# A change to a kernel

A Trainium2 kernel in raw Bass. Each change is traced through the code before it is run; then its result is given, and at the end why.

## The inputs

From the reference program:

~~~python
kernel_name = 'mk_prb_d1_jaxref_r8_0ba156'
~~~

The reference program's inputs, by name, type and shape:

~~~text
L0_attn_X: float32 [2, 1024, 256]
L0_attn_W_in: float32 [256, 768]
L0_attn_b_in: float32 [768]
L0_attn_W_out: float32 [256, 256]
L0_attn_b_out: float32 [256]
L0_attn_gamma: float32 [256]
L0_attn_beta: float32 [256]
L0_ffn_gate_w: float32 [16, 256]
L0_ffn_w_gate: float32 [16, 256, 176]
L0_ffn_w_up: float32 [16, 256, 176]
L0_ffn_w_down: float32 [16, 176, 256]
L0_ffn_sw_gate: float32 [256, 352]
L0_ffn_sw_up: float32 [256, 352]
L0_ffn_sw_down: float32 [352, 256]
~~~

## The kernel

This version passes the check below. Parts that the changes do not touch are left out, as marked.

~~~python
from contextlib import ExitStack
import concourse.bass as bass
from concourse import mybir
P = 128
TOKENS, D, BATCH = 2048, 256, 2
TILES = TOKENS // P
G = 4
GROUPS = TILES // G
GROUPS_B = GROUPS // BATCH
TILES_B = TILES // BATCH
DC = D // P
ROT = D // 2
HALF = ROT // 2
E, TOP, CAP = 16, 4, 128
I = 176
I2 = I - P
UP2 = 64
GU = 2 * P + UP2 + I2
KVR = 2 * D + E
IS = 352
SC = [P, P, IS - 2 * P]
ROW = D + E
SLOT_A, SLOT_B = 8, 16
EPS = 1e-5
WARM_UP = 7
GAP_PAIR = (0, 4, 0)
MIX_BANK = (6, 7, 6, 7, 6, 7, 6, 7, 4, 5, 0, 1, 2, 3, 4, 5)
MIX_FIRST = ((), (0, 1), (2,), (3,))
MIX_LAST = ((4,), (5,), (6,), (7,))
MIX_CHUNK = ((8, 9), (10, 11), (12, 13, 14, 15))
F32 = mybir.dt.float32
F32R = mybir.dt.float32r
F16 = mybir.dt.float16
I32 = mybir.dt.int32
U32 = mybir.dt.uint32
ALU = mybir.AluOpType
ACT = mybir.ActivationFunctionType
AX = mybir.AxisListType
C_ID = 0
C_TRI = C_ID + P
C_EXP = C_TRI + P
C_ASEL = C_EXP + E
C_I16 = C_ASEL + SLOT_A
C_TOK = C_I16 + E
C_SPARE = C_TOK + TILES
C_ROW = C_SPARE + 1
C_ALL = C_ROW + 2
def layer(nc, x, w_in, bias, wq_t, w_out, gb, w_gu, w_dn, sw_g, sw_u, sw_d,
          trig, consts, out):
    ctx = ExitStack()
    with ctx:
        def sb(name, shape, dt=F32):
            return ctx.enter_context(nc.sbuf_tensor(name, shape, dt))
        def sem(name):
            return ctx.enter_context(nc.semaphore(name))
        def sems(name, n):
            return [sem(f"{name}{i}") for i in range(n)]
        rows = nc.dram_tensor("rows", (TOKENS + CAP, ROW), F32, kind="Internal").ap()
        ysum = nc.dram_tensor("ysum", (TOKENS + CAP, D), F32, kind="Internal").ap()
        cst = sb("cst", [P, C_ALL])
        x_all = sb("x_all", [P, TILES, D])
        wi = sb("wi", [P, DC, 3 * D + E])
        wqt = sb("wqt", [P, DC, D])
        wo = sb("wo", [P, DC, D])
        sh = x_all
        gt = wi[:, :, 3 * D:3 * D + E]
        bias_row = sb("bias_row", [1, 4 * D])
        bin_row, bout_row = bias_row[:, 0:3 * D], bias_row[:, 3 * D:4 * D]
        gb_cols = sb("gb_cols", [P, 2 * DC])
        gam, bet = gb_cols[:, 0:DC], gb_cols[:, DC:2 * DC]
        trg = sb("trg", [P, TILES_B, D])
        ones3 = sb("ones3", [1, 4])
        bet3 = sb("bet3", [P, DC, 3])
        wkvr_s = sb("wkvr_s", [P, DC, 2, KVR], F32R)
        wkv_s, gt_s = wkvr_s[:, :, :, 0:2 * D], wkvr_s[:, :, :, 2 * D:KVR]
        swg_s, swu_s = sb("swg_s", [P, DC, 2, IS], F32R), sb("swu_s", [P, DC, 2, IS], F32R)
        swd_s = sb("swd_s", [P, 3, 2, D], F32R)
        b3h, b3u = sb("b3h", [3, 2 * D], F32R), sb("b3u", [3, 2 * D])
        b3 = sb("b3", [3, KVR], F32R)
        st6 = sb("st6", [P, G, 6])
        mv = sb("mv", [P, TILES, 2])
        rstd, s2 = sb("rstd", [P, TILES]), sb("s2", [P, TILES])
        lt = sb("lt", [P, 4, TILES])
        mhalf = sb("mhalf", [P, TILES])
        ihi = sb("ihi", [P, TILES], F32R)
        i3 = sb("i3", [P, TILES, 3])
        xn = sb("xn", [P, G, D])
        hl = sb("hl", [P, G, 2, DC, P], F32R)
        xt_all = sb("xt_all", [P, TILES, 2, DC, P], F32R)
        ib, ib_all = sb("ib", [3, G, P], F32R), sb("ib_all", [3, TILES, P], F32R)
        kv = sb("kv", [P, 2, KVR])
        junk = sb("junk", [P, 2, D])
        nrm = sb("nrm", [P, G, 2])
        wtok, wprod = sb("wtok", [P, G]), sb("wprod", [P, G])
        ph = sb("ph", [P, G, D + ROT])
        rot = sb("rot", [P, 2, ROT])
        acc = sb("acc", [P, BATCH, D + ROT])
        one_col = sb("one_col", [P, 1])
        ab = sb("ab", [1, BATCH, D + ROT])
        aq, af, arow = sb("aq", [1, BATCH, HALF]), sb("af", [1, BATCH, HALF]), sb("arow", [1, BATCH, D])
        acol = sb("acol", [P, BATCH * DC])
        aw = sb("aw", [P, BATCH, DC, D])
        bq3 = sb("bq3", [P, DC, 3])
        m_s = wkv_s.rearrange("p b h (c n) -> p b c h n", n=D)
        c3h, c3u, c3 = (r.rearrange("k (b n) -> k b n", b=BATCH) for r in (b3h[:, :], b3u[:, :], b3[:, 0:2 * D]))
        lg = sb("lg", [P, TILES, E])
        mx, ix = sb("mx", [P, G, 8]), sb("ix", [P, G, 8], U32)
        top1, ixf = sb("top1", [P, TILES]), sb("ixf", [P, TILES, TOP], F16)
        eq = sb("eq", [P, TILES, E, TOP], F16)
        ex, em = sb("ex", [P, TILES, E]), sb("em", [P, TILES, E])
        mask16 = sb("mask16", [P, TILES, E], F16)
        tri16, one16, exp16 = sb("tri16", [P, P], F16), sb("one16", [P, P], F16), sb("exp16", [P, E], F16)
        zsum, esum, einv = sb("zsum", [P, TILES]), sb("esum", [P, TILES]), sb("einv", [P, TILES])
        wd = sb("wd", [P, TILES, E])
        rank = sb("rank", [P, TILES, E])
        rank_i = sb("rank_i", [P, TILES, E], I32)
        ra_i, rb_i = sb("ra_i", [P, TILES, E], I32), sb("rb_i", [P, TILES, E], I32)
        ra, rb = sb("ra", [P, TILES, E], F16), sb("rb", [P, TILES, E], F16)
        iota_b, iota_k = sb("iota_b", [P, SLOT_B, E], F16), sb("iota_k", [P, E, TOP], F16)
        tok16 = sb("tok16", [P, TILES], F16)
        onehots = x_all[:, :, :].rearrange("p t d -> p (t d)").bitcast(F16)
        n_a, n_b = TILES * E * SLOT_A, TILES * E * SLOT_B
        oa = onehots[:, 0:n_a].rearrange("p (t a e) -> p t a e", t=TILES, e=E)
        oat = onehots[:, n_a:2 * n_a].rearrange("p (t a e) -> p t a e", t=TILES, e=E)
        ob = onehots[:, 2 * n_a:2 * n_a + n_b].rearrange("p (t b e) -> p t b e", t=TILES, e=E)
        diag, tb = sb("diag", [P, SLOT_B, E]), sb("tb", [P, SLOT_B])
        spread = sb("spread", [P, SLOT_A, SLOT_B], F16)
        slot_v, slot_e, slot_f = sb("slot_v", [P, E]), sb("slot_e", [P, E]), sb("slot_f", [P, E])
        idx = sb("idx", [P, E], I32)
        zero = sb("zero", [P, ROW])
        wgu = sb("wgu", [P, G, DC, GU])
        wdn = trg[:, :, :].rearrange("p (j c) n -> p j c n", c=2)
        idx_g, idx_s = sb("idx_g", [P, G], I32), sb("idx_s", [P, G], I32)
        xg = sb("xg", [P, G, ROW])
        sw_flat = wgu[:, :, :, :].rearrange("p j c n -> p (j c n)")
        swg = sw_flat[:, 0:DC * IS].rearrange("p (c n) -> p c n", c=DC)
        swu = sw_flat[:, DC * IS:2 * DC * IS].rearrange("p (c n) -> p c n", c=DC)
        swd = sw_flat[:, 2 * DC * IS:2 * DC * IS + 3 * D].rearrange("p (c n) -> p c n", c=3)
        ph_flat = ph[:, :, :].rearrange("p j n -> p (j n)")
        xgt = ph_flat[:, 0:2 * DC * P].rearrange("p (k c n) -> p k c n", k=2, c=DC)
        sil = ph_flat[:, 2 * DC * P:4 * DC * P].rearrange("p (k c n) -> p k c n", k=2, c=2)
        mid = junk[:, :, :].rearrange("p k (c n) -> p k c n", c=2)
        eo = kv[:, :, :].rearrange("p k n -> p (k n)")[:, 0:G * D].rearrange("p (j n) -> p j n", n=D)
        sg, smid = sb("sg", [P, 2, G * P]), sb("smid", [P, 2, G * P])
        w_flat, d_flat = sw_flat, trg[:, :, :].rearrange("p t n -> p (t n)")
        yin = [r[:, k * G * D:(k + 1) * G * D].rearrange("p (j n) -> p j n", n=D) for r in (w_flat, d_flat) for k in range(2)]
        smid_s = sb("smid_s", [P, 3, 2, G * P], F32R)
        bank = [ctx.enter_context(nc.psum_tensor(f"bank{i}", [P, 512], F32)) for i in range(8)]
        def f(ap):
            return ap.bitcast(F32)
        x_in = sems("x_in", GROUPS)
        ib_in, ib_set = sems("ib_in", 2), sem("ib_set")
        pool_passed, sp_passed = sem("pool_passed"), sem("sp_passed")
        cst_in, wi_in, trg_in, mix_in, sw_in = (sem(n) for n in ("cst_in", "wi_in", "trg_in", "mix_in", "sw_in"))
        ew_in = sems("ew_in", G)
        ones_set, prep_done, act_prep = sem("ones_set"), sem("prep_done"), sem("act_prep")
        pool_prep, a_pool, pe_prep = sem("pool_prep"), sem("a_pool"), sem("pe_prep")
        v2_chain, v2_ready, s2_ready, i3_chain = sem("v2_chain"), sem("v2_ready"), sem("s2_ready"), sem("i3_chain")
        st_chain, stats_done, ln_ready, i3_ready, norm_done = (sem(n) for n in ("st_chain", "stats_done", "ln_ready", "i3_ready", "norm_done"))
        xn_saved, xt_saved = sems("xn_saved", 2), sems("xt_saved", 2)
        x_saved = sem("x_saved")
        t_done, hi_done, lo_done = sem("t_done"), sem("hi_done"), sem("lo_done")
        ibt_done, ib_done, kv_done = sem("ibt_done"), sem("ib_done"), sem("kv_done")
        v_done, sq_done, prod_done, rot_done, tab_done = sem("v_done"), sem("sq_done"), sem("prod_done"), sem("rot_done"), sem("tab_done")
        w_ready, w_chain, acc_zero, acc_done_t, red_done = sem("w_ready"), sem("w_chain"), sem("acc_zero"), sem("acc_done_t"), sem("red_done")
        lg_kept, mx_done, ix_done, top_kept = sem("lg_kept"), sem("mx_done"), sem("ix_done"), sem("top_kept")
        ab_done, arow_done, acol_done, aw_done = (sem(n) for n in ("ab_done", "arow_done", "acol_done", "aw_done"))
        m_done, m_hi, m_lo, c_done, c3_done = (sem(n) for n in ("m_done", "m_hi", "m_lo", "c_done", "c3_done"))
        r_chain, lm_done, exp_done, wd_done, wd_saved = (sem(n) for n in ("r_chain", "lm_done", "exp_done", "wd_done", "wd_saved"))
        mask_done, rank_done, onehot_done, oa_done, table_done, spread_done, slot_done, idx_done = (
            sem(n) for n in ("mask_done", "rank_done", "onehot_done", "oa_done", "table_done", "spread_done", "slot_done", "idx_done"))
        zero_set, pads_saved = sem("zero_set"), sem("pads_saved")
        rows_ready = sem("rows_ready")
        idx_copied = sem("idx_copied")
        gath, scat_done = sems("gath", G), sem("scat_done")
        xt_e, xgt_done, gu_done, silu_done, mid_done, d_done, eo_done = (
            sem(n) for n in ("xt_e", "xgt_done", "gu_done", "silu_done", "mid_done", "d_done", "eo_done"))
        c3_chain, yx_done = sem("c3_chain"), sem("yx_done")
        sw_hi, sw_lo, const_done = sem("sw_hi"), sem("sw_lo"), sem("const_done")
        xn_in, y_in, out_sent = sem("xn_in"), sems("y_in", GROUPS), sems("out_sent", GROUPS + 1)
        sh_done, sg_done, sm_done, hi_m, lo_m, dn_done, kept = (
            sem(n) for n in ("sh_done", "sg_done", "sm_done", "hi_m", "lo_m", "dn_done", "kept"))
        att_done, half_done, ot_pool, ot_dve = sem("att_done"), sem("half_done"), sem("ot_pool"), sem("ot_dve")
        x_v = x.rearrange("b (t p) d -> p (b t) d", p=P)
        out_v = out.rearrange("b (t p) d -> p (b t) d", p=P)
        rows_v = rows.rearrange("(t p) d -> p t d", p=P)
        ysum_v = ysum.rearrange("(t p) d -> p t d", p=P)
        block = ctx.enter_context(nc.Block())
        def mm3(dst, lt_hi, lt_lo, r_hi, r_lo, start, stop):
            nc.tensor.matmul(dst, lt_hi, r_hi, start=start, stop=False)
            nc.tensor.matmul(dst, lt_hi, r_lo, start=False, stop=False)
            return nc.tensor.matmul(dst, lt_lo, r_hi, start=False, stop=stop)
        @block.sync
        def _(sp):
            def load_expert(e, j):
                sp.dma_start(wgu[:, j, :, :], w_gu[e, :, :].rearrange("(c p) n -> p c n", p=P)).then_inc(ew_in[j], 16)
                sp.dma_start(wdn[:, j, 0, :], w_dn[e, 0:P, :]).then_inc(ew_in[j], 16)
                sp.dma_start(wdn[0:I2, j, 1, :], w_dn[e, P:I, :]).then_inc(ew_in[j], 16)
            def load_x(g):
                sp.dma_start(x_all[:, g * G:(g + 1) * G, :], x_v[:, g * G:(g + 1) * G, :]).then_inc(x_in[g], 16)
            load_x(0)
            sp.dma_start(wi[:, :, :], w_in.rearrange("(c p) n -> p c n", p=P)).then_inc(wi_in, 16)
            for g in range(1, GROUPS):
                load_x(g)
            sp.dma_start(trg[:, :, :], trig.rearrange("(t p) c -> p t c", p=P)).then_inc(trg_in, 16)
            sp.dma_start(swg[:, :, :], sw_g.rearrange("(c p) n -> p c n", p=P)).then_inc(sw_in, 16)
            sp.dma_start(swu[:, :, :], sw_u.rearrange("(c p) n -> p c n", p=P)).then_inc(sw_in, 16)
            sp.dma_start(swd[:, 0:2, :], sw_d[0:2 * P, :].rearrange("(c p) n -> p c n", p=P)).then_inc(sw_in, 16)
            sp.dma_start(swd[0:SC[2], 2, :], sw_d[2 * P:IS, :]).then_inc(sw_in, 16)
            def save_xn(t, q):
                sp.wait_ge(norm_done, t + 2)
                sp.dma_start(rows_v[:, bass.ds(t, 2), 0:D], xn[:, 2 * q:2 * q + 2, :]).then_inc(xn_saved[q], 16)
            def save_xt(t, q):
                sp.wait_ge(lo_done, t + 2)
                sp.dma_start(f(xt_all[:, bass.ds(t, 2), :, :, :]).rearrange("p a h c n -> p (a h c n)"),
                             f(hl[:, 2 * q:2 * q + 2, :, :, :]).rearrange("p a h c n -> p (a h c n)")).then_inc(xt_saved[q], 16)
            def load_ib(t, q):
                sp.dma_start(f(ib[:, 2 * q:2 * q + 2, :]), f(ib_all[:, bass.ds(t, 2), :])).then_inc(ib_in[q], 16)
            save_xn(0, 0)
            save_xn(2, 1)
            save_xt(0, 0)
            with sp.Fori(0, GROUPS - 1) as h:
                for q in range(2):
                    save_xn(h * G + 2 * q + G, q)
                    save_xt(h * G + 2 * q + 2, 1 - q)
                    sp.wait_ge(kv_done, h * G + 2 * q + 2)
                    if q == 0:
                        sp.sem_inc(sp_passed, 1)
                        sp.wait_ge(ib_done, h + 2)
                    load_ib(h * G + 2 * q + G, q)
# ... lines 231 to 239 left out
            def load_xn(g):
                sp.dma_start(xn[:, :, :], rows_v[:, bass.ds(g * G, G), 0:D]).then_inc(xn_in, 16)
# ... lines 242 to 282 left out
            def await_ge(signal, count):
                pool.wait_ge(signal, count)
                if not isinstance(count, int):
                    pool.sem_inc(pool_passed, 1)
            def rstd_of(k, a, b):
                pool.wait_ge(stats_done, b // G)
                nc.gpsimd.tensor_tensor(rstd[:, a:b], lt[:, 0, a:b], mhalf[:, 0:b - a], ALU.pow).then_inc(ln_ready, 1)
            def s2_of(k, a, b):
                pool.wait_ge(v2_ready, k)
                nc.gpsimd.tensor_tensor(s2[:, a:b], lt[:, 3, a:b], mhalf[:, 0:b - a], ALU.pow).then_inc(s2_ready, 1)
# ... lines 293 to 326 left out
            def a_link(ins, n):
                ins.then_inc(a_pool, 1)
                pool.wait_ge(a_pool, n)
# ... lines 330 to 343 left out
            def gather(e, j, first):
                nc.gpsimd.tensor_copy(idx_g[:, j:j + 1], idx[:, bass.ds(e, 1)]).then_inc(idx_copied, 1)
                await_ge(idx_copied, e + 1 if first else 2 * e - 3)
                nc.gpsimd.indirect_dma_start(out=xg[:, j, :], out_offset=None, in_=rows,
                                             in_offset=bass.IndirectOffsetOnAxis(ap=idx_g[:, j:j + 1], axis=0)).then_inc(gath[j], 16)
            def scatter(e, j, last):
                if not (isinstance(e, int) and e == 0):
                    await_ge(scat_done, 16 * e)
                nc.gpsimd.tensor_copy(idx_s[:, j:j + 1], idx[:, bass.ds(e, 1)]).then_inc(idx_copied, 1)
                await_ge(idx_copied, (E + 1 + e) if last else (2 * e + G + 2))
                nc.gpsimd.indirect_dma_start(out=ysum, out_offset=bass.IndirectOffsetOnAxis(ap=idx_s[:, j:j + 1], axis=0),
                                             in_=eo[:, j, :], in_offset=None, compute_op=ALU.add).then_inc(scat_done, 16)
# ... lines 356 to 359 left out
            def moe_body(h, last=False):
                for j in range(G):
                    e = h * G + j
                    await_ge(eo_done, e + 1)
                    if not last:
                        gather(e + G, j, False)
                    scatter(e, j, last)
# ... lines 367 to 370 left out
            def add_y(g):
                pool.wait_ge(y_in[g], 16)
                for j in range(0, G, 2):
                    t = g * G + j
                    pool.wait_ge(half_done, t + 1)
                    nc.gpsimd.tensor_tensor(sh[:, t, :], sh[:, t, :], yin[g][:, j, :], ALU.add).then_inc(ot_pool, 1)
# ... lines 377 to 385 left out
        def _(act):
# ... lines 387 to 389 left out
            def hi(g, j, first):
                t = g * G + j
                if not first:
                    act.wait_ge(kv_done, t - G + 1)
                    act.wait_ge(xt_saved[j // 2], g * 16)
                act.wait_ge(t_done, t + 1)
                nc.scalar.activation(hl[:, j, 0, :, :], bank[4 + j % 2][:, 0:D].rearrange("p (c n) -> p c n", c=DC),
                                     ACT.Copy).then_inc(hi_done, 1)
            def ones_rows(g):
                act.wait_ge(ibt_done, g + 1)
                if g == 0:
                    nc.scalar.activation(ib[:, :, :], bank[2][0:3, :].rearrange("p (j n) -> p j n", j=G), ACT.Copy).then_inc(ib_set, 1)
                nc.scalar.activation(ib_all[:, g * G:(g + 1) * G, :], bank[2 + g % 2][0:3, :].rearrange("p (j n) -> p j n", j=G), ACT.Copy).then_inc(ib_done, 1)
# ... lines 403 to 449 left out
            def shared(g, c, pair):
                n, k, q = SC[c], c % 2, g * 3 + c
                if not (isinstance(g, int) and q < 2):
                    act.wait_ge(sm_done, q - 1 if c else q)
                act.wait_ge(sh_done, q + 1)
                nc.scalar.activation(sg[0:n, k, :], bank[pair][0:n, :], ACT.Silu).then_inc(sg_done, 1)
                act.wait_ge(sm_done, q + 1)
                if not (isinstance(g, int) and g == 0):
                    act.wait_ge(dn_done, 2 * g)
                nc.scalar.activation(smid_s[0:n, c, 0, :], smid[0:n, k, :], ACT.Copy).then_inc(hi_m, 1)
# ... lines 460 to 470 left out
            def evac(e, k):
                if not (isinstance(e, int) and e < 2):
                    act.wait_ge(gu_done, e - 1)
                act.wait_ge(xt_e, e + 1)
                nc.scalar.activation(xgt[:, k, :, :], bank[4 + k][:, 0:D].rearrange("p (c n) -> p c n", c=DC),
                                     ACT.Copy).then_inc(xgt_done, 1)
            def silu(e, k):
                if not (isinstance(e, int) and e < 2):
                    act.wait_ge(mid_done, 2 * (e - 1))
                act.wait_ge(gu_done, e + 1)
                nc.scalar.activation(sil[:, k, 0, :], bank[k][:, 0:P], ACT.Silu).then_inc(silu_done, 1)
                nc.scalar.activation(sil[0:I2, k, 1, :], bank[k][0:I2, 2 * P:3 * P], ACT.Silu).then_inc(silu_done, 1)
            def moe_body(h, first=False, last=False):
                for j in range(G):
                    e = h * G + j
                    if not (last and j == G - 1):
                        evac(e + 1, (j + 1) % 2)
                    silu(e, j % 2)
                    if not first and not last and j < 3:
                        shared(h, j, 6)
# ... lines 491 to 502 left out
        def _(dve):
            def stats(g):
                dve.wait_ge(x_in[g], 16)
                if g > 0:
                    dve.wait_ge(st_chain, g * 8)
                for j in range(G):
                    nc.vector.bn_stats(st6[:, j, :], x_all[:, g * G + j, :]).then_inc(st_chain, 1)
                dve.wait_ge(st_chain, g * 8 + G)
                for j in range(G):
                    nc.vector.bn_aggr(mv[:, g * G + j, :], st6[:, j, :]).then_inc(st_chain, 1)
                dve.wait_ge(st_chain, g * 8 + 8)
                nc.vector.tensor_scalar(lt[:, 0, g * G:(g + 1) * G], mv[:, g * G:(g + 1) * G, 1], EPS, None, ALU.add).then_inc(stats_done, 1)
            def second_var(k, a, b):
                dve.wait_ge(ln_ready, k)
                nc.vector.tensor_tensor(lt[:, 1, a:b], rstd[:, a:b], rstd[:, a:b], ALU.mult).then_inc(v2_chain, 1)
                dve.wait_ge(v2_chain, 2 * k - 1)
                nc.vector.tensor_tensor(lt[:, 2, a:b], lt[:, 1, a:b], mv[:, a:b, 1], ALU.mult).then_inc(v2_chain, 1)
                dve.wait_ge(v2_chain, 2 * k)
                nc.vector.tensor_scalar(lt[:, 3, a:b], lt[:, 2, a:b], EPS, None, ALU.add).then_inc(v2_ready, 1)
            def inverse(k, a, b):
                dve.wait_ge(s2_ready, k)
                nc.vector.tensor_tensor(lt[:, 0, a:b], lt[:, 3, a:b], s2[:, a:b], ALU.mult).then_inc(i3_chain, 1)
                dve.wait_ge(i3_chain, 2 * k - 1)
                nc.vector.tensor_copy(ihi[:, a:b], lt[:, 0, a:b]).then_inc(i3_chain, 1)
                dve.wait_ge(i3_chain, 2 * k)
                nc.vector.tensor_copy(i3[:, a:b, 0:2], f(ihi[:, a:b]).unsqueeze(2).to_broadcast([P, b - a, 2])).then_inc(i3_ready, 1)
                nc.vector.tensor_tensor(i3[:, a:b, 2], lt[:, 0, a:b], f(ihi[:, a:b]), ALU.subtract).then_inc(i3_ready, 1)
            def norm(g, j, first):
                t = g * G + j
                dve.wait_ge(ln_ready, 1 if first else 2 if isinstance(g, int) and g == 1 else 3)
                if not first:
                    dve.wait_ge(t_done, t - G + 1)
                    dve.wait_ge(xn_saved[j // 2], g * 16)
                nc.vector.tensor_scalar(xn[:, j, :], x_all[:, t, :], mv[:, bass.ds(t, 1), 0], rstd[:, bass.ds(t, 1)],
                                        ALU.subtract, ALU.mult).then_inc(norm_done, 1)
            def lo(g, j, first):
                t = g * G + j
                dve.wait_ge(hi_done, t + 1)
                nc.vector.tensor_tensor(hl[:, j, 1, :, :], bank[4 + j % 2][:, 0:D].rearrange("p (c n) -> p c n", c=DC),
                                        f(hl[:, j, 0, :, :]), ALU.subtract).then_inc(lo_done, 1)
# ... lines 543 to 558 left out
            def accumulate(g, j, b, first):
                t = g * G + j
                dve.wait_ge(acc_done_t, t) if not (first and j == 0) else dve.wait_ge(acc_zero, 1)
                dve.wait_ge(tab_done, t + 1)
                dve.wait_ge(w_ready, t + 1)
                nc.vector.scalar_tensor_tensor(acc[:, b, :], ph[:, j, :], wtok[:, j:j + 1], acc[:, b, :], ALU.mult, ALU.add).then_inc(acc_done_t, 1)
            def keep_top(g):
                dve.wait_ge(mx_done, g * G + G)
                nc.vector.tensor_scalar(top1[:, bass.ds(g * G, G)], mx[:, :, 0], 0.0, None, ALU.add).then_inc(top_kept, 1)
                dve.wait_ge(ix_done, g * G + G)
                nc.vector.tensor_scalar(ixf[:, bass.ds(g * G, G), :], ix[:, :, 0:TOP], 0.0, None, ALU.add).then_inc(top_kept, 1)
# ... lines 570 to 632 left out
            def link(ins):
                chain[0] += 1
                ins.then_inc(r_chain, 1)
                dve.wait_ge(r_chain, chain[0])
            def shared_mid(g, c, pair):
                n, k, q = SC[c], c % 2, g * 3 + c
                if not (isinstance(g, int) and q < 2):
                    dve.wait_ge(lo_m, q - 1 if c else q)
                dve.wait_ge(sg_done, q + 1)
                nc.vector.tensor_tensor(smid[0:n, k, :], sg[0:n, k, :], bank[pair + 1][0:n, :], ALU.mult).then_inc(sm_done, 1)
            def shared_lo(g, c):
                n, k, q = SC[c], c % 2, g * 3 + c
                dve.wait_ge(hi_m, q + 1)
                nc.vector.tensor_tensor(smid_s[0:n, c, 1, :], smid[0:n, k, :], f(smid_s[0:n, c, 0, :]), ALU.subtract).then_inc(lo_m, 1)
            def keep(g, pair):
                dve.wait_ge(xn_in, 16 * g + 16)
                for q in range(2):
                    dve.wait_ge(dn_done, 2 * g + q + 1)
                    nc.vector.tensor_tensor(sh[:, bass.ds(g * G + 2 * q, 2), :], xn[:, 2 * q:2 * q + 2, :],
                                            bank[pair + q][:, :].rearrange("p (j n) -> p j n", j=2), ALU.add).then_inc(kept, 1)
# ... lines 653 to 665 left out
            link(nc.vector.tensor_scalar(ra_i[:, :, :], rank_i[:, :, :], 4, None, ALU.logical_shift_right))
            link(nc.vector.tensor_copy(ra[:, :, :], ra_i[:, :, :]))
            dve.wait_ge(x_saved, 16)
            nc.vector.tensor_tensor(oa[:, :, :, :], ra[:, :, :].unsqueeze(2).to_broadcast([P, TILES, SLOT_A, E]),
                                    iota_b[:, 0:SLOT_A, :].unsqueeze(1).to_broadcast([P, TILES, SLOT_A, E]),
                                    ALU.is_equal).then_inc(onehot_done, 1)
            link(nc.vector.tensor_scalar(rb_i[:, :, :], rank_i[:, :, :], SLOT_B - 1, None, ALU.bitwise_and))
            link(nc.vector.tensor_copy(rb[:, :, :], rb_i[:, :, :]))
            nc.vector.tensor_tensor(ob[:, :, :, :], rb[:, :, :].unsqueeze(2).to_broadcast([P, TILES, SLOT_B, E]),
                                    iota_b[:, :, :].unsqueeze(1).to_broadcast([P, TILES, SLOT_B, E]),
                                    ALU.is_equal).then_inc(onehot_done, 1)
            shared_mid(0, 0, GAP_PAIR[0])
            dve.wait_ge(exp_done, 1)
            link(nc.vector.tensor_reduce(zsum[:, :], ex[:, :, :], axis=AX.X, op=ALU.add))
            link(nc.vector.tensor_tensor(em[:, :, :], ex[:, :, :], mask16[:, :, :], ALU.mult))
            link(nc.vector.tensor_reduce(esum[:, :], em[:, :, :], axis=AX.X, op=ALU.add))
            link(nc.vector.scalar_tensor_tensor(esum[:, :], zsum[:, :], 1e-20, esum[:, :], ALU.mult, ALU.add))
            link(nc.vector.reciprocal(einv[:, :], esum[:, :]))
            nc.vector.tensor_tensor(wd[:, :, :], em[:, :, :], einv[:, :].unsqueeze(2).to_broadcast([P, TILES, E]), ALU.mult).then_inc(wd_done, 1)
            dve.wait_ge(table_done, 1)
            link(nc.vector.tensor_tensor(diag[:, :, :], bank[6][:, 0:E * SLOT_B].rearrange("p (b e) -> p b e", e=E),
                                         cst[:, C_EXP:C_EXP + E].unsqueeze(1).to_broadcast([P, SLOT_B, E]), ALU.mult))
            link(nc.vector.tensor_reduce(tb[:, :], diag[:, :, :], axis=AX.X, op=ALU.add))
            nc.vector.tensor_tensor(spread[:, :, :], tb[:, :].unsqueeze(1).to_broadcast([P, SLOT_A, SLOT_B]),
                                    cst[:, C_ASEL:C_ASEL + SLOT_A].unsqueeze(2).to_broadcast([P, SLOT_A, SLOT_B]), ALU.mult).then_inc(spread_done, 1)
            shared_lo(0, 0)
            dve.wait_ge(acol_done, 1)
            link(nc.vector.tensor_copy(acol[:, :], bank[2][:, 384:384 + BATCH * DC]))
            nc.vector.tensor_copy(bq3[:, :, :], bank[2][:, 392:392 + DC * 3].rearrange("p (c k) -> p c k", c=DC)).then_inc(aw_done, 1)
            dve.wait_ge(mix_in, 32)
            for b in range(BATCH):
                for c in range(DC):
                    nc.vector.tensor_scalar(aw[:, b, c, :], wo[:, c, :], acol[:, b * DC + c:b * DC + c + 1], None, ALU.mult).then_inc(aw_done, 1)
            dve.wait_ge(slot_done, 1)
            link(nc.vector.tensor_copy(slot_v[:, :], bank[6][:, 256:256 + E]))
            link(nc.vector.tensor_scalar(slot_e[:, :], slot_v[:, :], 0.0, cst[:, C_SPARE:C_SPARE + 1], ALU.is_equal, ALU.mult))
            link(nc.vector.tensor_tensor(slot_f[:, :], slot_v[:, :], slot_e[:, :], ALU.add))
            nc.vector.tensor_scalar(idx[:, :], slot_f[:, :], -1.0, None, ALU.add).then_inc(idx_done, 1)
            shared_mid(0, 1, GAP_PAIR[1])
            shared_lo(0, 1)
            shared_mid(0, 2, GAP_PAIR[2])
            shared_lo(0, 2)
            for b in range(BATCH):
                for c in range(DC):
                    dve.wait_ge(m_hi, b * DC + c + 1)
                    nc.vector.scalar_tensor_tensor(m_s[:, b, c, 1, :], bank[2 + b * DC + c][:, 0:D], gam[:, c:c + 1], f(m_s[:, b, c, 0, :]),
                                                   ALU.mult, ALU.subtract).then_inc(m_lo, 1)
            keep(0, 0)
            def gated(e, k):
                if not (isinstance(e, int) and e < 2):
                    dve.wait_ge(d_done, e - 1)
                dve.wait_ge(silu_done, 2 * e + 2)
                nc.vector.tensor_tensor(mid[:, k, 0, :], sil[:, k, 0, :], bank[k][:, P:2 * P], ALU.mult).then_inc(mid_done, 1)
                nc.vector.tensor_tensor(mid[0:I2, k, 1, :], sil[0:I2, k, 1, :], bank[k][UP2:UP2 + I2, 2 * P:3 * P], ALU.mult).then_inc(mid_done, 1)
            def weigh(eh, j, first):
                e = eh * G + j
                if not first:
                    dve.wait_ge(scat_done, 16 * (e - G + 1))
                dve.wait_ge(d_done, e + 1)
                nc.vector.tensor_scalar(eo[:, j, :], bank[2 + j % 2][:, 0:D], xg[:, j, bass.ds(D + e, 1)], None, ALU.mult).then_inc(eo_done, 1)
            def mix(t):
                dve.wait_ge(kept, 2 * (t // G) + 2)
                dve.wait_ge(att_done, t + 1)
                nc.vector.scalar_tensor_tensor(sh[:, t, :], bank[MIX_BANK[t]][:, 0:D], s2[:, t:t + 1], sh[:, t, :], ALU.mult, ALU.add).then_inc(half_done, 1)
            def moe_body(h, first=False, second=False, last=False):
                for j in range(G):
                    e = h * G + j
                    early = first or (second and j == 0)
                    gated(e, j % 2)
                    if not (first and j == 0):
                        weigh(h + (j - 1) // G, (j - 1) % G, early)
                    if first and j == 0:
                        dve.wait_ge(c3_chain, 2)
                        nc.vector.scalar_tensor_tensor(c3[:, :, :], bank[7][0:3, :].rearrange("p (b n) -> p b n", b=BATCH), cst[0:3, C_ROW:C_ROW + 1],
                                                       c3u[:, :, :], ALU.mult, ALU.add).then_inc(c3_done, 1)
                    for t in MIX_FIRST[j] if first else MIX_LAST[j] if last else ():
                        mix(t)
                    if not first and not last:
                        if j < 3:
                            shared_mid(h, j, 6)
                            shared_lo(h, j)
                        else:
                            keep(h, 6)
            moe_body(0, first=True)
            moe_body(1, second=True)
            with dve.Fori(2, E // G - 1) as h:
                moe_body(h)
            moe_body(E // G - 1, last=True)
            weigh(E // G - 1, G - 1, False)
            def add_y(g):
                dve.wait_ge(y_in[g], 16)
                for j in (1, 3):
                    t = g * G + j
                    dve.wait_ge(half_done, t + 1)
                    nc.vector.tensor_tensor(sh[:, t, :], sh[:, t, :], yin[g][:, j, :], ALU.add).then_inc(ot_dve, 1)
            last_g = GROUPS - 1
            for c in range(3):
                shared_mid(last_g, c, 6)
                shared_lo(last_g, c)
                for t in MIX_CHUNK[c]:
                    if t < last_g * G:
                        mix(t)
            for g in range(last_g):
                add_y(g)
            for j in range(G):
                t = last_g * G + j
                dve.wait_ge(yx_done, j // 2 + 1)
                dve.wait_ge(att_done, t + 1)
                nc.vector.scalar_tensor_tensor(sh[:, t, :], bank[MIX_BANK[t]][:, 0:D], s2[:, t:t + 1], xn[:, j, :], ALU.mult, ALU.add).then_inc(half_done, 1)
            for q in range(2):
                t = last_g * G + 2 * q
                dve.wait_ge(half_done, t + 2)
                dve.wait_ge(dn_done, 2 * last_g + q + 1)
                nc.vector.tensor_tensor(sh[:, t:t + 2, :], sh[:, t:t + 2, :], bank[6 + q][:, :].rearrange("p (j n) -> p j n", j=2), ALU.add).then_inc(kept, 1)
        @block.tensor
        def _(pe):
            ident = cst[:, C_ID:C_ID + P]
            pe.wait_ge(zero_set, 1)
            for _ in range(WARM_UP):
                nc.tensor.matmul(bank[6][:, 0:ROW], zero[:, 0:P], zero[:, :], start=True, stop=True)
            def turn(g, j, first):
                t = g * G + j
                pe.wait_ge(norm_done, t + 1)
                if not (first and j < 2):
                    pe.wait_ge(lo_done, t - 1)
                for c in range(DC):
                    last = nc.tensor.transpose(bank[4 + j % 2][:, c * P:(c + 1) * P], xn[:, j, c * P:(c + 1) * P], ident)
                last.then_inc(t_done, 1)
            def turn_rows(g):
                pe.wait_ge(i3_ready, min(2 * g + 2, 6))
                if g == 1:
                    pe.wait_ge(prep_done, 4)
                if g >= 2:
                    pe.wait_ge(ib_done, g - 1)
                for j in range(G):
                    last = nc.tensor.transpose(bank[2 + g % 2][0:3, j * P:(j + 1) * P], i3[:, g * G + j, :], ident)
                last.then_inc(ibt_done, 1)
            def keys(g, j, first):
                t = g * G + j
                if not (first and j < 2):
                    pe.wait_ge(sq_done, 2 * t - 2)
                pe.wait_ge(lo_done, t + 1)
                if first and j == 0:
                    pe.wait_ge(prep_done, 3)
                halves = ((bank[j % 2][:, 0:D], slice(0, D)), (bank[6 + j % 2][:, 0:D + E], slice(D, KVR)))
                for dst, n in halves:
                    for c in range(DC):
                        mm3(dst, hl[:, j, 0, c, :], hl[:, j, 1, c, :], wkvr_s[:, c, 0, n], wkvr_s[:, c, 1, n], c == 0, False)
                if first and j == 0:
                    pe.wait_ge(ib_set, 1)
                if not first and j % 2 == 0:
                    pe.wait_ge(ib_in[j // 2], 16 * g)
                if first and j == 0:
                    pe.wait_ge(prep_done, 5)
                for dst, n in halves:
                    last = nc.tensor.matmul(dst, ib[:, j, :], b3[:, n], start=False, stop=True)
                last.then_inc(kv_done, 1)
            def body(g, first=False, last=False):
                for j in range(G):
                    if j < 2:
                        turn(g, j + 2, first)
                    elif not last:
                        turn(g + 1, j - 2, False)
                    keys(g, j, first)
                    if first and j == 2:
                        turn_rows(1)
                    if first and j == 3:
                        turn_rows(2)
                        turn_rows(3)
            pe.wait_ge(cst_in, 16)
            turn(0, 0, True)
            turn(0, 1, True)
            pe.wait_ge(ones_set, 4)
            pe.wait_ge(wi_in, 48)
            for c in range(DC):
                nc.tensor.matmul(bank[3][0:3, :], bet3[:, c, :], wi[:, c, D:3 * D], start=c == 0, stop=False)
            nc.tensor.matmul(bank[3][0:3, :], ones3[:, 0:3], bin_row[:, D:3 * D], start=False, stop=True).then_inc(pe_prep, 1)
            turn_rows(0)
            body(0, first=True)
            with pe.Fori(1, GROUPS - 1) as g:
                body(g)
            body(GROUPS - 1, last=True)
            pe.wait_ge(ib_done, GROUPS)
            for c in range(DC):
                for k in range(DC):
                    nc.tensor.matmul(bank[2][:, 392 + c * 3:395 + c * 3], wi[:, k, c * P:(c + 1) * P], bet3[:, k, :], start=k == 0, stop=False)
                nc.tensor.matmul(bank[2][:, 392 + c * 3:395 + c * 3], bin_row[:, c * P:(c + 1) * P], ones3[:, 0:3], start=False, stop=True)
            def shared(g, c, pair):
                n, q = SC[c], g * 3 + c
                if not isinstance(g, int) or g > 0:
                    pe.wait_ge(sm_done, q)
                if not (isinstance(g, int) and g == 0) and c == 0:
                    pe.wait_ge(kept, 2 * g)
                for w_s, dst in ((swg_s, bank[pair]), (swu_s, bank[pair + 1])):
                    for d in range(DC):
                        xr = xt_all[:, bass.ds(g * G, G), :, d, :]
                        last = mm3(dst[0:n, :].rearrange("p (t n) -> p t n", n=P), w_s[:, d, 0, c * P:c * P + n], w_s[:, d, 1, c * P:c * P + n],
                                   xr[:, :, 0, :], xr[:, :, 1, :], d == 0, d == DC - 1)
                last.then_inc(sh_done, 1)
            def shared_down(g, pair):
                pe.wait_ge(lo_m, g * 3 + 3)
                for j in range(G):
                    for c in range(3):
                        n = SC[c]
                        last = mm3(bank[pair + j // 2][:, j % 2 * D:(j % 2 + 1) * D], smid_s[0:n, c, 0, j * P:(j + 1) * P],
                                   smid_s[0:n, c, 1, j * P:(j + 1) * P], swd_s[0:n, c, 0, :], swd_s[0:n, c, 1, :], c == 0, c == 2)
                    if j % 2 == 1:
                        last.then_inc(dn_done, 1)
            for q in range(2):
                pe.wait_ge(xt_saved[q], 16)
            pe.wait_ge(sw_lo, 2)
            pe.wait_ge(sq_done, 2 * TILES)
            shared(0, 0, GAP_PAIR[0])
            pe.wait_ge(acc_done_t, TILES)
            for b in range(BATCH):
                last = nc.tensor.matmul(bank[2 + b][0:1, 0:D + ROT], one_col[:, :], acc[:, b, :], start=True, stop=True)
            last.then_inc(red_done, 1)
            pe.wait_ge(mask_done, 1)
            pe.wait_ge(const_done, 5)
            pe.wait_ge(sq_done, 2 * TILES)
            nc.tensor.matmul(bank[7][:, 0:TILES * E], tri16[:, :], mask16[:, :, :].rearrange("p t e -> p (t e)"), start=True, stop=False)
            for t in range(TILES - 1):
                n = TILES - 1 - t
                last = nc.tensor.matmul(bank[7][:, (t + 1) * E:TILES * E].rearrange("p (t e) -> p t e", e=E), one16[:, :],
                                        mask16[:, t:t + 1, :].to_broadcast([P, n, E]), start=False, stop=t == TILES - 2)
            last.then_inc(rank_done, 1)
            pe.wait_ge(arow_done, 3)
            for b in range(BATCH):
                for c in range(DC):
                    last = nc.tensor.matmul(bank[2][:, 384 + b * DC + c:385 + b * DC + c], arow[0:1, b, c * P:(c + 1) * P], ones3[0:1, 0:1],
                                            start=True, stop=True)
            last.then_inc(acol_done, 1)
            pe.wait_ge(lo_done, TILES)
            shared(0, 1, GAP_PAIR[1])
            pe.wait_ge(onehot_done, 2)
            pe.wait_ge(oa_done, 1)
            for t in range(TILES):
                last = nc.tensor.matmul(bank[6][:, 0:E * SLOT_B], oat[:, t, :, :].rearrange("p a e -> p (a e)"),
                                        ob[:, t, :, :].rearrange("p b e -> p (b e)"), start=t == 0, stop=t == TILES - 1)
            last.then_inc(table_done, 1)
            pe.wait_ge(sm_done, 1)
            shared(0, 2, GAP_PAIR[2])
            pe.wait_ge(spread_done, 1)
            nc.tensor.matmul(bank[6][:, 256:256 + E], spread[:, :, :].rearrange("p a b -> p (a b)"), exp16[:, :],
                             start=True, stop=True).then_inc(slot_done, 1)
            pe.wait_ge(aw_done, 1 + BATCH * DC)
            pe.wait_ge(mix_in, 32)
            for b in range(BATCH):
                for c in range(DC):
                    if b * DC + c == 2:
                        pe.wait_ge(sm_done, 2)
                    for k in range(DC):
                        last = nc.tensor.matmul(bank[2 + b * DC + c][:, 0:D], wqt[:, k, c * P:(c + 1) * P], aw[:, b, k, :], start=k == 0, stop=k == DC - 1)
                    last.then_inc(m_done, 1)
            pe.wait_ge(onehot_done, 1)
            for b in range(BATCH):
                for k in range(DC):
                    nc.tensor.matmul(bank[7][0:3, b * D:(b + 1) * D], bq3[:, k, :], aw[:, b, k, :], start=k == 0, stop=False)
                last = nc.tensor.matmul(bank[7][0:3, b * D:(b + 1) * D], ones3[:, 0:3], bout_row[:, :], start=False, stop=True)
            last.then_inc(c_done, 1)
            pe.wait_ge(sw_lo, 4)
            pe.wait_ge(sm_done, 3)
            shared_down(0, 0)
            def turn_rows_e(e, j, h):
                pe.wait_ge(gath[j], 16 * (h + 1))
                if not (isinstance(e, int) and e < 2):
                    pe.wait_ge(xgt_done, e - 1)
                for c in range(DC):
                    last = nc.tensor.transpose(bank[4 + j % 2][:, c * P:(c + 1) * P], xg[:, j, c * P:(c + 1) * P], ident)
                last.then_inc(xt_e, 1)
            def gate_up(e, j, h):
                k = j % 2
                pe.wait_ge(ew_in[j], 48 * (h + 1))
                if not (isinstance(e, int) and e < 2):
                    pe.wait_ge(mid_done, 2 * (e - 1))
                pe.wait_ge(xgt_done, e + 1)
                for q, (lo_, n) in enumerate(((0, P), (P, P), (2 * P, UP2 + I2))):
                    for c in range(DC):
                        last = nc.tensor.matmul(bank[k][0:n, q * P:(q + 1) * P], wgu[:, j, c, lo_:lo_ + n], xgt[:, k, c, :],
                                                start=c == 0, stop=c == DC - 1)
                last.then_inc(gu_done, 1)
            def down(e, j, first):
                k = j % 2
                pe.wait_ge(mid_done, 2 * e + 2)
                if not first:
                    pe.wait_ge(eo_done, e - 1)
                nc.tensor.matmul(bank[2 + k][:, 0:D], mid[:, k, 0, :], wdn[:, j, 0, :], start=True, stop=False)
                nc.tensor.matmul(bank[2 + k][:, 0:D], mid[0:I2, k, 1, :], wdn[0:I2, j, 1, :], start=False, stop=True).then_inc(d_done, 1)
            def moe_body(h, first=False, last=False):
                for j in range(G):
                    e = h * G + j
                    if not (last and j == G - 1):
                        turn_rows_e(e + 1, (j + 1) % G, h + (j + 1) // G)
                    gate_up(e, j, h)
                    if not (first and j == 0):
                        down(e - 1, (j - 1) % G, first and j <= 2)
                    if first and j == 1:
                        pe.wait_ge(idx_done, 1)
                        pe.wait_ge(c3_done, 1)
                    if last and j == 0:
                        pe.wait_ge(kept, 2 * GROUPS - 2)
                    for t in MIX_FIRST[j] if first else MIX_LAST[j] if last else ():
                        mixed(t)
                    if not first and not last:
                        if j < 3:
                            shared(h, j, 6)
                        else:
                            shared_down(h, 6)
            def mixed(t):
                b, dst = t // TILES_B, bank[MIX_BANK[t]][:, 0:D]
                if 2 <= t < 8:
                    pe.wait_ge(half_done, t - 1)
                if t >= 14:
                    pe.wait_ge(half_done, t - 5)
                for d in range(DC):
                    mm3(dst, xt_all[:, t, 0, d, :], xt_all[:, t, 1, d, :], m_s[:, b, d, 0, :], m_s[:, b, d, 1, :], d == 0, False)
                nc.tensor.matmul(dst, ib_all[:, t, :], c3[:, b, :], start=False, stop=True).then_inc(att_done, 1)
            for q in range(2):
                pe.wait_ge(xt_saved[q], 16 * TILES // 4)
            pe.wait_ge(m_lo, BATCH * DC)
            turn_rows_e(0, 0, 0)
            pe.wait_ge(kept, 2)
            moe_body(0, first=True)
            pe.wait_ge(half_done, G)
            with pe.Fori(1, E // G - 1) as h:
                moe_body(h)
            moe_body(E // G - 1, last=True)
            down(E - 1, G - 1, False)
            pe.wait_ge(half_done, 8)
            pe.wait_ge(mid_done, 2 * E)
            for c in range(3):
                shared(GROUPS - 1, c, 6)
                for t in MIX_CHUNK[c]:
                    if MIX_BANK[t] == 2:
                        pe.wait_ge(eo_done, E)
                    mixed(t)
            shared_down(GROUPS - 1, 6)
def kernel(L0_attn_X, L0_attn_W_in, L0_attn_b_in, L0_attn_W_out, L0_attn_b_out, L0_attn_gamma, L0_attn_beta,
           L0_ffn_gate_w, L0_ffn_w_gate, L0_ffn_w_up, L0_ffn_w_down, L0_ffn_sw_gate, L0_ffn_sw_up, L0_ffn_sw_down):
    import numpy as np
    import concourse.bacc as bacc
    from concourse.bass_utils import run_bass_kernel_spmd as run
    order = np.concatenate([np.arange(0, ROT, 2), np.arange(1, ROT, 2), np.arange(ROT, D)])
    w_in, b_in = np.asarray(L0_attn_W_in), np.asarray(L0_attn_b_in)
    cols = np.concatenate([order + k * D for k in range(3)])
    w_gate, w_up = np.asarray(L0_ffn_w_gate), np.asarray(L0_ffn_w_up)
    gap = np.zeros((E, D, UP2 - I2), np.float32)
    w_gu = np.concatenate([w_gate[:, :, :P], w_up[:, :, :P], w_gate[:, :, P:], gap, w_up[:, :, P:]], axis=2)
    seq = TOKENS // BATCH
    inv = (1.0 / np.float32(10000.0) ** (np.arange(0, ROT, 2, dtype=np.float32) / np.float32(ROT))).astype(np.float32)
    angle = (np.arange(seq, dtype=np.float32)[:, None] * inv[None, :]).astype(np.float64)
    cos, sin = np.cos(2 * angle) / 4, np.sin(2 * angle) / 4
    trig = np.concatenate([cos, -cos, -sin, -sin], axis=1).astype(np.float32)
    p = np.arange(P)
    consts = np.zeros((P, C_ALL), np.float32)
    consts[:, C_ID:C_ID + P] = np.eye(P)
    consts[:, C_TRI:C_TRI + P] = p[:, None] < p[None, :]
    consts[:, C_EXP:C_EXP + E] = (p[:, None] % E) == np.arange(E)[None, :]
    consts[:, C_ASEL:C_ASEL + SLOT_A] = (p[:, None] // E) == np.arange(SLOT_A)[None, :]
    consts[:, C_I16:C_I16 + E] = np.arange(E)[None, :]
    consts[:, C_TOK:C_TOK + TILES] = P * np.arange(TILES)[None, :] + p[:, None] + 1
    consts[:, C_SPARE] = TOKENS + 1 + p
    consts[0:3, C_ROW] = (0, 1, 0)
    consts[0:3, C_ROW + 1] = (1, -1, 1)
    ins = {
        "x": L0_attn_X, "w_in": np.concatenate([w_in[:, cols], np.asarray(L0_ffn_gate_w).T], axis=1),
        "bias": np.concatenate([b_in[cols], np.asarray(L0_attn_b_out)])[None, :], "wq_t": w_in[:, order].T,
        "w_out": np.asarray(L0_attn_W_out)[order, :],
        "gb": np.concatenate([np.asarray(a).reshape(DC, P).T for a in (L0_attn_gamma, L0_attn_beta)], axis=1),
        "w_gu": w_gu, "w_dn": L0_ffn_w_down,
        "sw_g": L0_ffn_sw_gate, "sw_u": L0_ffn_sw_up, "sw_d": L0_ffn_sw_down, "trig": trig, "consts": consts,
    }
    nc = bacc.Bacc("TRN2", target_bir_lowering=False, num_devices=1)
    arrays, args = {}, []
    for name, a in ins.items():
        a = np.ascontiguousarray(a)
        arrays[f"in_{name}"] = a
        args.append(nc.dram_tensor(f"in_{name}", a.shape, mybir.dt.from_np(a.dtype), kind="ExternalInput").ap())
    args.append(nc.dram_tensor("out", (BATCH, TOKENS // BATCH, D), F32, kind="ExternalOutput").ap())
    layer(nc, *args)
    r = run(nc, [arrays], core_ids=[0])
    return r.results[0]["out"]
~~~

## The check

Each version is built for the chip and then run in the instruction-level simulator with its race detector on. The run must end, and the outputs must be finite and agree with the reference within bounds. A version can fail by a data race, a semaphore race, a deadlock, NaN or inf, wrong values, a read of memory that it has not written, or a refusal by the build. The simulator fills memory that was never written with NaN and refuses most reads of bytes that still belong to an earlier tile. The race detector takes semaphore waits and drains, with what follows from them, as order. Queue order serves between TensorE's matmuls and transposes, except in the row-tile case below; on another engine it does not order a compute instruction's write after an earlier compute instruction's read, whatever the distance. It also counts as data races, when nothing orders them, two engines on one PSUM bank and 32-partition quadrant, reads included; two matmuls from different row tiles of one tiling mode into one bank and quadrant; and two Pool instructions in which different Q7 cores both read or both write the same 16 partitions, the cores being counted from each operand's start partition. A wait on an engine's compute instruction covers its earlier compute instructions. Most reads of SBUF or PSUM bytes last written under another tensor's name are refused, padding included.

## Change 1, to the kernel above

~~~diff
--- before.py
+++ after.py
@@ -863,10 +863,12 @@
                                    xr[:, :, 0, :], xr[:, :, 1, :], d == 0, d == DC - 1)
                 last.then_inc(sh_done, 1)
             def shared_down(g, pair):
-                pe.wait_ge(lo_m, g * 3 + 3)
+                pe.wait_ge(sg_done, g * 3 + 3)
                 for j in range(G):
                     for c in range(3):
                         n = SC[c]
+                        if j == 0:
+                            pe.wait_ge(lo_m, g * 3 + c + 1)
                         last = mm3(bank[pair + j // 2][:, j % 2 * D:(j % 2 + 1) * D], smid_s[0:n, c, 0, j * P:(j + 1) * P],
                                    smid_s[0:n, c, 1, j * P:(j + 1) * P], swd_s[0:n, c, 0, :], swd_s[0:n, c, 1, :], c == 0, c == 2)
                     if j % 2 == 1:
~~~

### Trace

1. The diff has one hunk, in `shared_down` on the tensor engine. The first wait changes from `lo_m >= 3g+3` to `sg_done >= 3g+3`. Inside the loops, at j == 0 only, `pe.wait_ge(lo_m, g * 3 + c + 1)` precedes each c. The places touched are PSUM `bank[pair]` and `bank[pair+1]`, `smid_s[:, c, 0/1, :]`, and the counts of `sg_done` and `lo_m`. Operands, shapes and start/stop flags stay as they were.

2. What each count means. ACT's `shared(g, c, pair)` reads `bank[pair]` in the Silu and increments `sg_done` once, so its count is q+1 with q = 3g+c. DVE's `shared_mid` waits `sg_done >= q+1`, reads `bank[pair + 1]` and increments `sm_done`. `shared_lo` waits `hi_m >= q+1`, writes `smid_s[0:n, c, 1, :]` and increments `lo_m`. Each counter has a single producing engine, stepping q in order. ACT's calls for g = 0 and for the last group lie in omitted lines, but DVE already waits for the same counts.

3. Does the c-th matmul read `smid_s` too early? For g = 0 the waits are `lo_m` 1, 2, 3; for g = 2 they are 7, 8, 9; for g = 3 they are 10, 11, 12. Count 3g+c+1 is reached only when `shared_lo(g, c)` has completed, so the low half of chunk c is written. That instruction itself waited `hi_m >= q+1`, so ACT's high half of chunk c is written as well. At j = 1, 2, 3 no wait stands, yet PE has already passed 3g+3 at j = 0, c = 2. Both halves are covered on every trip.

4. Is `bank[pair]` overwritten while it is still being read? The first product goes to `bank[pair + 0]`, columns 0:D, while DVE may still be in chunk 2. The bank's reader in this phase is ACT's Silu, and the last one, q = 3g+2, raises `sg_done` to 3g+3. The new first wait asks for exactly that value, and it covers the earlier Silus too. The Trainium skill's PSUM page makes two engines on one bank and quadrant a collision, reads included, so the wait is needed, and it is present.

5. What about `bank[pair + 1]`, which `shared_mid(g, 2)` may still be reading when j = 0 starts? PE reaches that bank only at j = 2 (`j // 2` = 1). Before that, at j = 0, c = 2, it waited `lo_m >= 3g+3`; `shared_lo(g, 2)` follows `shared_mid(g, 2)` on DVE, and a wait covers the engine's earlier instructions. During j = 0 and 1 the DVE read sits in another bank: 7 against 6, or 1 against 0 for group 0. For group 0, `pe.wait_ge(sm_done, 3)` also precedes the call. No collision follows.

6. Earlier users of the pair: in the loop, `shared(g, 0)` already waited `kept >= 2g`, so DVE's `keep` of the previous group has left banks 6 and 7. In the last group, PE has waited `half_done >= 8` before `shared`, so the mixes in banks 6 and 7 are read out. The `MIX_CHUNK` tiles use banks 4, 5 and 0 to 5, none of them in pair 6.

7. Can the waits inside the accumulation stall for ever? `lo_m = 3g+3` needs `hi_m`, which needs `sm_done`, which needs `sg_done` and `sh_done`; ACT's `dn_done >= 2g` refers to the previous group. None needs a result of this `shared_down`. The old code waited for the same final `lo_m` before j = 0, and `sg_done >= 3g+3` is a prerequisite of that count, so no new cycle arises. In `Fori` the value `g * 3 + c + 1` is the same register arithmetic as the `q + 1` used on other engines.

8. Does a pause change the sum? A wait writes no PSUM, and no other matmul comes between. j = 0 runs c = 0, 1, 2 into columns 0:D with start only at c = 0; j = 1 starts columns D:2D after j = 0's stop. The bits cleared by that second start belong to a finished sum.

9. Reuse of `smid_s` by the next group: ACT waits `dn_done >= 2g`, raised at j = 1 and j = 3 after all reads, and DVE's low write follows `hi_m`. This is intact.

10. Weighing: the riskiest new access is the j = 0, c = 0 write to `bank[pair]` while chunk 2 is unfinished; `pe.wait_ge(sg_done, g * 3 + 3)` closes it, and the per-chunk `lo_m` waits close the operand reads. No fault remains, so a pass is expected.

Verdict before the run: it passes the check (chance of passing: 95 in 100).

### Result

The version passed the check.

## Why change 1 passed

A near version failed with a data race:

~~~text
PsumBankConflict: PSUM bank conflict (core 0): Activation READ(bank6) and the earlier PE WRITE(bank6) both use PSUM bank 6, partitions 0-31, and nothing orders them: the earlier instruction is PE instruction #558 and engine Activation is only synchronized with PE instructions through #547.
Prior Instruction I-2674 :  PE Matmult wait:S[lo_m]>=R[PE_tmp_2593] out=[dt.float32@bank6_set:[[512, 128], [1, 256]]] in=[dt.float32r@swd_s_set:[[1536, 128], [1, 256]], dt.float32r@smid_s_set:[[3072, 128], [1, 128]]] start_tensor_calc=True stop_tensor_calc=False tile_size=(128, 128) tile_position=(0, 0) 
[cut]
~~~

From that version to this one:

~~~diff
--- before.py
+++ after.py
@@ -28,5 +28,5 @@
 MIX_FIRST = ((), (0, 1), (2,), (3,))
 MIX_LAST = ((4,), (5,), (6,), (7,))
-MIX_CHUNK = ((8, 9), (10, 11, 12), (13, 14, 15))
+MIX_CHUNK = ((8, 9), (10, 11), (12, 13, 14, 15))
 F32 = mybir.dt.float32
 F32R = mybir.dt.float32r
@@ -864,4 +864,5 @@
                 last.then_inc(sh_done, 1)
             def shared_down(g, pair):
+                pe.wait_ge(sg_done, g * 3 + 3)
                 for j in range(G):
                     for c in range(3):
~~~

The weak place is the first matmul of `shared_down`. It writes `bank[pair]`, the bank that ACT's `nc.scalar.activation(sg[0:n, k, :], bank[pair][0:n, :], ACT.Silu)` reads for chunk 2. The per-chunk wait at c = 0 asks only for `lo_m` 3g+1, which covers chunk 0 and says nothing of the chunk 2 Silu. The line `pe.wait_ge(sg_done, g * 3 + 3)` asks for all three Silus of the group.

The near version lacks that line, and its run stopped on bank 6. The message names an Activation read against a PE Matmult that waits on a register-held `lo_m` and takes `swd_s` and `smid_s`, with start set. That is the loop's first down matmul with c = 0; the read is likely the chunk 2 Silu, since the message does not print it. The other altered line, `MIX_CHUNK`, serves only the tail after the loop and does not bear on this message.

The rule stands in the message and on the Trainium skill's PSUM page: two engines on one bank and quadrant must be ordered, reads included. In the kernel before the change, the single wait for `lo_m` 3g+3 implied every Silu. `bank[pair + 1]` is reached only at j = 2, after `lo_m` 3g+3.

On a chip. No chip run of this version is shown, and a pass in the simulator leaves that open.

The trace in hindsight. The forecast was right. Step 4 decided it: it found the Silu as the reader of `bank[pair]` and matched the count 3g+3 to `sg_done`. Step 5 closed the DVE reader of the second bank, and step 3 closed the `smid_s` reads. Step 6 gives a reason that does not fit the loop's first trip: `keep(0, 0)` read banks 0 and 1, and what freed banks 6 and 7 for group 1 is `pe.wait_ge(half_done, G)` before the loop; its conclusion holds. The counts recompute: `lo_m` 1 to 3, 7 to 9 and 10 to 12 for groups 0, 2 and 3, and banks 0 and 1 or 6 and 7 for the pair. Step 2 rested on left-out lines for ACT's calls outside the loop, and said so. The pass settles, for the simulator only, that the counts there match and that the split waits do not deadlock.

To carry over. When one late wait before a matmul group is split into per-chunk waits, check which readers of the output PSUM banks the late wait also covered, and whether another wait orders each of them before the first write to its bank.
